# Two-layer ViT tower: ordering of the query and key evacuation from PSUM, and the scratch write in layer norm

A Trainium2 kernel in raw Bass, reviewed for correctness before it was run.

## The reference

~~~python
import numpy as np
import jax
import jax.numpy as jnp
def _softmax(x, axis=-1):
    return jax.nn.softmax(x, axis=axis)
def _gelu(x):
    return jax.nn.gelu(x, approximate=True)
def _silu(x):
    return jax.nn.silu(x)
def _sigmoid(x):
    return jax.nn.sigmoid(x)
def _layernorm(x, axis=-1, eps=1e-05):
    m = jnp.mean(x, axis=axis, keepdims=True)
    v = jnp.var(x, axis=axis, keepdims=True)
    return (x - m) / jnp.sqrt(v + eps)
def _scatter_add(tgt, idx, src, axis=0):
    return tgt.at[idx].add(src)
def _segment_sum(src, seg, n):
    return jax.ops.segment_sum(src, seg, n)
kernel_name = 'mk_vit_tower_postln_d1_tok_img768_r4_76e0e3'
def setup_inputs(seed: int=0):
    np.random.seed(seed)
    _w = jnp.asarray
    def _rec_inputs():
        import jax
        import jax.numpy as jnp
        _rk = jax.random.key(seed)
        x = -9.25966e-05 + 0.999892 * jax.random.normal(jax.random.fold_in(_rk, 1), (64, 3, 112, 112), jnp.float32)
        return x
    x = _rec_inputs()
    def _L0_tok_setup():
        import jax, jax.numpy as jnp
        import numpy as np
        PATCH = 16
        EMBED = 192
        key = jax.random.key(seed)
        k1, k2 = jax.random.split(key)
        x = jax.random.normal(k1, (64, 3, 128, 96), dtype=jnp.float32)
        W = jax.random.normal(k2, (EMBED, 3 * PATCH * PATCH), dtype=jnp.float32) * (1.0 / np.sqrt(3 * PATCH * PATCH))
        return {'x': x, 'W': W}
    _L0_tok_all = _L0_tok_setup()
    _L0_tok_in = {k: v for k, v in _L0_tok_all.items() if k in ('W',)}
    del _L0_tok_all
    def _L0_attn_setup():
        import jax, jax.numpy as jnp
        import numpy as np
        N_HEAD = 12
        key = jax.random.key(seed)
        ks = jax.random.split(key, 6)
        B, T, C = (8, 256, 192)
        x = jax.random.normal(ks[0], (B, T, C), dtype=jnp.float32)
        w_attn = jax.random.normal(ks[1], (C, 3 * C), dtype=jnp.float32) * 0.02
        b_attn = jnp.zeros((3 * C,), dtype=jnp.float32)
        w_proj = jax.random.normal(ks[2], (C, C), dtype=jnp.float32) * 0.02
        b_proj = jnp.zeros((C,), dtype=jnp.float32)
        rel_emb = jax.random.normal(ks[3], (2 * 256 - 1, C // N_HEAD), dtype=jnp.float32) * 0.02
        return {'x': x, 'w_attn': w_attn, 'b_attn': b_attn, 'w_proj': w_proj, 'b_proj': b_proj, 'rel_emb': rel_emb}
    _L0_attn_all = _L0_attn_setup()
    _L0_attn_in = {k: v for k, v in _L0_attn_all.items() if k in ('w_attn', 'b_attn', 'w_proj', 'b_proj', 'rel_emb')}
    del _L0_attn_all
    def _L0_ffn_setup():
        import jax, jax.numpy as jnp
        import numpy as np
        DIM = 192
        NUM_HEADS = 12
        HEAD_DIM = DIM // NUM_HEADS
        SCALE = HEAD_DIM ** (-0.5)
        NUM_EXPERTS = 8
        RANK = 16
        ALPHA = 32
        TOPK = 2
        SCALING = ALPHA / RANK
        B, S = (8, 256)
        key = jax.random.key(seed)
        ks = jax.random.split(key, 12)
        d, e, r = (DIM, NUM_EXPERTS, RANK)
        inp = {'x': jax.random.normal(ks[0], (B, S, d), jnp.float32), 'Wg': jax.random.normal(ks[1], (e, d), jnp.float32) * 0.02, 'bg': jax.random.normal(ks[2], (e,), jnp.float32) * 0.02, 'Wqkv': jax.random.normal(ks[3], (3 * d, d), jnp.float32) * 0.02, 'bqkv': jax.random.normal(ks[4], (3 * d,), jnp.float32) * 0.02, 'Wproj': jax.random.normal(ks[5], (d, d), jnp.float32) * 0.02, 'bproj': jax.random.normal(ks[6], (d,), jnp.float32) * 0.02, 'A': jax.random.normal(ks[7], (e, r, d), jnp.float32) * 0.05, 'ba': jax.random.normal(ks[8], (e, r), jnp.float32) * 0.02, 'Bm': jax.random.normal(ks[9], (e, 3 * d, r), jnp.float32) * 0.05, 'bb': jax.random.normal(ks[10], (e, 3 * d), jnp.float32) * 0.02}
        return inp
    _L0_ffn_all = _L0_ffn_setup()
    _L0_ffn_in = {k: v for k, v in _L0_ffn_all.items() if k in ('Wg', 'bg', 'Wqkv', 'bqkv', 'Wproj', 'bproj', 'A', 'ba', 'Bm', 'bb')}
    del _L0_ffn_all
    return {'x': x, 'L0_tok_W': _L0_tok_in['W'], 'L0_attn_w_attn': _L0_attn_in['w_attn'], 'L0_attn_b_attn': _L0_attn_in['b_attn'], 'L0_attn_w_proj': _L0_attn_in['w_proj'], 'L0_attn_b_proj': _L0_attn_in['b_proj'], 'L0_attn_rel_emb': _L0_attn_in['rel_emb'], 'L0_ffn_Wg': _L0_ffn_in['Wg'], 'L0_ffn_bg': _L0_ffn_in['bg'], 'L0_ffn_Wqkv': _L0_ffn_in['Wqkv'], 'L0_ffn_bqkv': _L0_ffn_in['bqkv'], 'L0_ffn_Wproj': _L0_ffn_in['Wproj'], 'L0_ffn_bproj': _L0_ffn_in['bproj'], 'L0_ffn_A': _L0_ffn_in['A'], 'L0_ffn_ba': _L0_ffn_in['ba'], 'L0_ffn_Bm': _L0_ffn_in['Bm'], 'L0_ffn_bb': _L0_ffn_in['bb']}
def reference(x, L0_tok_W, L0_attn_w_attn, L0_attn_b_attn, L0_attn_w_proj, L0_attn_b_proj, L0_attn_rel_emb, L0_ffn_Wg, L0_ffn_bg, L0_ffn_Wqkv, L0_ffn_bqkv, L0_ffn_Wproj, L0_ffn_bproj, L0_ffn_A, L0_ffn_ba, L0_ffn_Bm, L0_ffn_bb):
    import jax
    import jax.numpy as jnp
    def _L0_tok_ref(x, W):
        import jax, jax.numpy as jnp
        import numpy as np
        PATCH = 16
        EMBED = 192
        B, C, H, Wd = x.shape
        p = PATCH
        hp, wp = (H // p, Wd // p)
        patches = x.reshape(B, C, hp, p, wp, p).transpose(0, 1, 2, 4, 3, 5)
        patches = patches.reshape(B, C, hp * wp, p, p).transpose(0, 2, 1, 3, 4)
        patches = patches.reshape(B, hp * wp, C * p * p)
        return jnp.einsum('bnd,ed->bne', patches, W)
    def _L0_attn_ref(x, w_attn, b_attn, w_proj, b_proj, rel_emb):
        import jax, jax.numpy as jnp
        import numpy as np
        N_HEAD = 12
        b, t, c = x.shape
        h = N_HEAD
        d = c // h
        scale = d ** (-0.5)
        qkv = x @ w_attn + b_attn
        q, k, v = jnp.split(qkv, 3, axis=-1)
        split_heads = lambda z: z.reshape(b, t, h, d).transpose(0, 2, 1, 3)
        q, k, v = map(split_heads, (q, k, v))
        q = q * scale
        scores = jnp.einsum('bhid,bhjd->bhij', q, k)
        rel = rel_emb[:t]
        rel = jnp.concatenate([jnp.zeros_like(rel[:1]), rel], axis=0)[:-1]
        scores = scores + jnp.einsum('bhid,jd->bhij', q, rel)
        causal = jnp.tril(jnp.ones((t, t), dtype=bool))
        scores = jnp.where(causal, scores, -jnp.inf)
        probs = jax.nn.softmax(scores, axis=-1)
        y = jnp.einsum('bhij,bhjd->bhid', probs, v)
        y = y.transpose(0, 2, 1, 3).reshape(b, t, c)
        return y @ w_proj + b_proj
    def _L0_ffn_ref(x, Wg, bg, Wqkv, bqkv, Wproj, bproj, A, ba, Bm, bb):
        import jax, jax.numpy as jnp
        import numpy as np
        DIM = 192
        NUM_HEADS = 12
        HEAD_DIM = DIM // NUM_HEADS
        SCALE = HEAD_DIM ** (-0.5)
        NUM_EXPERTS = 8
        RANK = 16
        ALPHA = 32
        TOPK = 2
        SCALING = ALPHA / RANK
        B, S = (8, 256)
        b, s, d = x.shape
        t = b * s
        xf = x.reshape(t, d)
        probs = jax.nn.softmax(xf @ Wg.T + bg, axis=-1)
        top_w, top_idx = jax.lax.top_k(probs, TOPK)
        combine = jnp.zeros((t, NUM_EXPERTS), x.dtype).at[jnp.arange(t)[:, None], top_idx].add(top_w)
        h = jnp.einsum('td,erd->ter', xf, A) + ba
        hw = h * combine[:, :, None]
        delta = jnp.einsum('ter,eor->to', hw, Bm) + combine @ bb
        delta = delta * SCALING
        qkv = xf @ Wqkv.T + bqkv + delta
        qkv = qkv.reshape(b, s, 3, NUM_HEADS, HEAD_DIM)
        qkv = jnp.transpose(qkv, (2, 0, 3, 1, 4))
        q, k, v = (qkv[0], qkv[1], qkv[2])
        attn = jax.nn.softmax(jnp.einsum('bhsd,bhtd->bhst', q, k) * SCALE, axis=-1)
        out = jnp.einsum('bhst,bhtd->bhsd', attn, v)
        out = jnp.transpose(out, (0, 2, 1, 3)).reshape(b, s, d)
        return out @ Wproj.T + bproj
    h = _L0_tok_ref(x, L0_tok_W)
    h = _layernorm(h + _L0_attn_ref(h, L0_attn_w_attn, L0_attn_b_attn, L0_attn_w_proj, L0_attn_b_proj, L0_attn_rel_emb), axis=-1)
    h = _layernorm(h + _L0_ffn_ref(h, L0_ffn_Wg, L0_ffn_bg, L0_ffn_Wqkv, L0_ffn_bqkv, L0_ffn_Wproj, L0_ffn_bproj, L0_ffn_A, L0_ffn_ba, L0_ffn_Bm, L0_ffn_bb), axis=-1)
    return h
_drawn_inputs = setup_inputs
def setup_inputs(seed=0):
    import zlib
    import numpy as np
    out = dict(_drawn_inputs(seed))
    spreads = {'L0_attn_b_attn': (0.0, 0.267), 'L0_attn_b_proj': (0.0, 0.1)}
    factors = {'L0_attn_rel_emb': 8.0,
     'L0_ffn_Wg': 8.0,
     'L0_ffn_bg': 8.0,
     'L0_ffn_Wqkv': 3.971,
     'L0_ffn_bqkv': 8.0,
     'L0_ffn_Wproj': 3.498,
     'L0_ffn_bproj': 21.832,
     'L0_ffn_A': 8.0,
     'L0_ffn_ba': 8.0,
     'L0_ffn_Bm': 8.0,
     'L0_ffn_bb': 8.0}
    for name, (base, spread) in spreads.items():
        noise = np.random.default_rng([zlib.crc32(name.encode()), seed]).standard_normal(out[name].shape)
        drawn = base * np.exp(spread * noise) if base else spread * noise
        out[name] = jnp.asarray(drawn.astype(out[name].dtype))
    for name, factor in factors.items():
        out[name] = (out[name] * factor).astype(out[name].dtype)
    return out
~~~

## The kernel before

This version failed with a data race:

~~~text
PsumBankConflict: PSUM bank conflict (core 0): Activation READ(ps) and the earlier DVE READ(ps) both use PSUM bank 0, partitions 0-31, and nothing orders them: the earlier instruction is DVE instruction #143 and engine Activation is only synchronized with DVE instructions through #142. Two engines may not access one 2048-byte PSUM bank within the same 32-partition quadrant at the same time, reads included and whether or not their bytes overlap (here partitions 0-95 on DVE and 0-95 on Activation): the bank is one single-ported RAM per partition and the hardware does not arbitrate. On trn2 the NEFF runs to completion and NRT reports TRAINIUM_NC_ERROR_TYPE_PSUM_COLLISION (NRT_EXEC_COMPLETED_WITH_ERR, code 1004), a colliding read can return corrupted data and a colliding Activation or DVE write is mostly dropped; measured for every pairing of a PE write, an Activation read or write and a DVE read or write in one block, clean across quadrants and across banks. Order the two with a semaphore wait, or put them on different banks. (neuron-cc's scheduler fences such pairs, in a pass concourse does not run; Tile serializes the accesses to each PSUM bank.)
Prior Instruction I-1829 : DVE TensorTensor wait:S[qk_done1]>=1 out=[dt.float32@kt1_set:[[196, 96], [1, 196]]] in=[dt.float32@ps_set+196:[[4096, 96], [1, 196]], dt.float32@relk_set:[[98, 96], [49, 2], [0, 2], [1, 49]]] op=AluOpType.add  update:S[k_ready1]++1
[cut]
~~~

~~~python
from contextlib import ExitStack
from types import SimpleNamespace
import concourse.bass as bass
from concourse import mybir
F32 = mybir.dt.float32
BF16 = mybir.dt.bfloat16
U32 = mybir.dt.uint32
ALU = mybir.AluOpType
ACT = mybir.ActivationFunctionType
AX = mybir.AxisListType
def build(nc, x, tok_w, w_attn, b_attn, w_proj, b_proj, rel_emb, wg, bg, wqkv, bqkv, wproj2, bproj2,
          lora_a, lora_ba, lora_b, lora_bb, out):
    NB, CH, HI, WI = x.shape
    E, PD = tok_w.shape
    PATCH = 16
    HP, WP = HI // PATCH, WI // PATCH
    S = HP * WP
    SEQ = 2
    T = SEQ * S
    TILES = NB // SEQ
    GB = 16
    GROUPS = NB // GB
    GT = GB // SEQ
    GP = HP * GB
    H = 12
    D = E // H
    C = E // 2
    HC = H // 2
    KX = PD // 128
    NE, R, _ = lora_a.shape
    ER = NE * R
    QKV = 3 * E
    PB = 64
    PP = PB + S
    PAIRS = H // 2
    SCALE = float(D) ** -0.5
    LORA_SCALE = 32 / R
    EPS = 1e-5
    NEG = -1e30
    assert PD == KX * 128 and S <= PB and D * 2 == 32 and ER == 128 and 6 * 98 == H * S
    with ExitStack() as ctx:
        def sb(name, shape, dt=F32):
            return ctx.enter_context(nc.sbuf_tensor(name, shape, dt))
        def sem(name):
            return ctx.enter_context(nc.semaphore(name))
        ps = ctx.enter_context(nc.psum_tensor("ps", [128, 8, 512], F32))
        ident = sb("ident", [128, 128])
        ident_bf = sb("ident_bf", [128, 128], BF16)
        causal = sb("causal", [128, HC * S], BF16)
        headmask = sb("headmask", [C, HC])
        iota8i = sb("iota8i", [PP, NE], mybir.dt.int32)
        iota8 = sb("iota8", [PP, NE])
        eps_col = sb("eps_col", [T, 1])
        two_rows = sb("two_rows", [1 + NE, 1])
        tokw_raw = sb("tokw_raw", [C, 2, PD])
        xr = sb("xr", [GP, CH * WP, PATCH * PATCH])
        xr_flat = xr[0:C].rearrange("p a b -> p (a b)")
        wqkv_raw = xr_flat[:, 0:6 * E].rearrange("p (m k) -> p m k", m=6)
        wproj_raw = xr_flat[:, 6 * E:8 * E].rearrange("p (m k) -> p m k", m=2)
        bm_raw = xr_flat[:, 8 * E:8 * E + 6 * ER].rearrange("p (m e r) -> p m e r", m=6, e=NE)
        a_raw = sb("a_raw", [ER, E])
        g_raw = sb("g_raw", [NE, E])
        b6_raw = sb("b6_raw", [6, C])
        rel_raw = sb("rel_raw", [S, HC, D])
        ext_raw = sb("ext_raw", [1 + NE, QKV])
        tokw = sb("tokw", [128, KX, E])
        w1 = sb("w1", [C, 2, QKV])
        p1 = sb("p1", [C + 1, 2, E])
        b6 = sb("b6", [C, 6])
        qbias = sb("qbias", [C, 2])
        relt = sb("relt", [C, S])
        relk = sb("relk", [C, 2, S])
        w2 = sb("w2", [C + 1 + NE, 2, QKV])
        b2 = sb("b2", [ER, QKV])
        p2 = sb("p2", [C + 1, 2, E])
        lora = sb("lora", [C + 1, 2, ER + NE])
        xb = [sb(f"xb{u}", [GP, CH, PATCH * WI]) for u in range(2)]
        xt = sb("xt", [128, KX, GB * S])
        hstage = [sb(f"hstage{u}", [T, E]) for u in range(2)]
        h_all = sb("h_all", [T, TILES * E])
        ht_all = sb("ht_all", [C, TILES * 2 * T])
        def layer(n, bank):
            L = SimpleNamespace(n=n, bq=bank, bm=bank + 1, bs=bank + 2)
            L.ht = sb(f"ht{n}", [C + 1 + NE, 2, 128])
            L.qt = sb(f"qt{n}", [C, 2, T])
            L.kt = sb(f"kt{n}", [C, 2, T])
            L.kbd = sb(f"kbd{n}", [C, 2, SEQ, HC, S])
            L.vbd = sb(f"vbd{n}", [128, SEQ, E])
            L.mx = sb(f"mx{n}", [PP, H])
            L.p = sb(f"probs{n}", [PP, H, 64])
            L.sum = sb(f"sum{n}", [PP, H])
            L.rsum = sb(f"rsum{n}", [PP, H])
            L.pt = sb(f"pt{n}", [PP, PAIRS, PP])
            L.yt = sb(f"yt{n}", [C + 1, 2, T])
            L.res = sb(f"res{n}", [T, E])
            L.st = sb(f"st{n}", [T, 6])
            L.mv = sb(f"mv{n}", [T, 2])
            L.lnv = sb(f"lnv{n}", [T, 1])
            L.rstd = sb(f"rstd{n}", [T, 1])
            for name in ("ht_ready", "qk_done", "v_done", "q_ready", "k_ready", "kbd_ready", "v_ready",
                         "scores_done", "mx_ready", "sub_ready", "exp_ready", "sum_ready", "rsum_ready",
                         "p_ready", "ptr_done", "pt_ready_a", "pt_ready_b", "pv_done", "yt_ready",
                         "proj_done", "res_ready", "st_ready", "mv_ready", "lnv_ready", "rstd_ready", "ln_ready"):
                setattr_(L, name, sem(f"{name}{n}"))
            return L
        def setattr_(ns, name, value):
            ns.__dict__[name] = value
        L1 = layer(1, 0)
        L2 = layer(2, 4)
        h1s = sb("h1s", [T, E])
        o_sb = sb("o_sb", [T, E])
        hwt = sb("hwt", [ER, 128])
        nmax = sb("nmax", [PP, 1])
        ex = sb("ex", [PP, NE])
        esum = sb("esum", [PP, 1])
        resum = sb("resum", [PP, 1])
        top8 = sb("top8", [PP, 8])
        idx8 = sb("idx8", [PP, 8], U32)
        idxf = sb("idxf", [PP, 2])
        en = sb("en", [PP, NE])
        pick0 = sb("pick0", [PP, NE])
        pick1 = sb("pick1", [PP, NE])
        comb = sb("comb", [PP, 1 + NE])
        hw = sb("hw", [PP, ER])
        tokw_loaded = sem("tokw_loaded")
        weights_loaded = sem("weights_loaded")
        x_loaded = [sem(f"x_loaded{u}") for u in range(2)]
        rel_zeroed = sem("rel_zeroed")
        pool_step = sem("pool_step")
        consts_ready = sem("consts_ready")
        dve_consts = sem("dve_consts")
        prep_tr = sem("prep_tr")
        prep_act = sem("prep_act")
        prep_dve = sem("prep_dve")
        prep_extra = sem("prep_extra")
        xr_ready = sem("xr_ready")
        xtr_done = sem("xtr_done")
        xt_act = sem("xt_act")
        xt_dve = sem("xt_dve")
        emb_done = sem("emb_done")
        hstage_ready = sem("hstage_ready")
        htr_done = sem("htr_done")
        htall_ready = sem("htall_ready")
        hall_ready = sem("hall_ready")
        tr2_done = sem("tr2_done")
        lora_done = sem("lora_done")
        nmax_ready = sem("nmax_ready")
        ex_ready = sem("ex_ready")
        router_step = sem("router_step")
        hw_ready = sem("hw_ready")
        hwtr_done = sem("hwtr_done")
        hwt_ready = sem("hwt_ready")
        h1_kept = sem("h1_kept")
        out_stored = sem("out_stored")
        W_DMAS = 27
        prep = []
        for half in range(2):
            for k in range(0, KX, 3):
                prep.append(([(tokw_raw[:, half, (k + j) * 128:(k + j + 1) * 128], j * C) for j in range(3)],
                             128, 3 * C, tokw[:, k:k + 3, half * C:(half + 1) * C], 1.0))
        TOK_PREP = len(prep)
        for kc in range(2):
            for m in range(0, 6, 3):
                prep.append(([(wqkv_raw[:, m + j, kc * C:(kc + 1) * C], j * C) for j in range(3)],
                             C, 3 * C, w2[0:C, kc, m * C:(m + 3) * C], 1.0))
        for m in range(0, 6, 3):
            prep.append(([(bm_raw[:, m + j, :, :].rearrange("p e r -> p (e r)"), j * C) for j in range(3)],
                         ER, 3 * C, b2[:, m * C:(m + 3) * C], LORA_SCALE))
        for kc in range(2):
            prep.append(([(wproj_raw[:, j, kc * C:(kc + 1) * C], j * C) for j in range(2)],
                         C, 2 * C, p2[0:C, kc, :], 1.0))
            prep.append(([(a_raw[:, kc * C:(kc + 1) * C], 0), (g_raw[:, kc * C:(kc + 1) * C], ER)],
                         C, ER + NE, lora[0:C, kc, :], 1.0))
        prep.append(([(b6_raw[:, :], 0)], C, 6, b6[:, :], 1.0))
        prep.append(([(rel_raw[:, :, :].rearrange("p h d -> p (h d)"), 0)], C, S, relt[:, :], 1.0))
        N_PREP = len(prep)
        XE = 2 * WP
        def run(eng, iteration):
            for i in range(3):
                iteration(i, lambda s, i=i: i >= s)
            with eng.Fori(3, TILES) as i:
                iteration(i, lambda s: True)
            for i in range(TILES, TILES + 3):
                iteration(i, lambda s, i=i: i - s < TILES)
        def at(eng, semaphore, n):
            if not (isinstance(n, int) and n <= 0):
                eng.wait_ge(semaphore, n)
        block = ctx.enter_context(nc.Block())
        @block.sync
        def _(sp):
            def load_x(g):
                src = x[g * GB:(g + 1) * GB].rearrange("b c (h q) w -> h b c (q w)", q=PATCH)
                for hp in range(HP):
                    sp.dma_start(xb[g % 2][hp * GB:(hp + 1) * GB], src[hp]).then_inc(x_loaded[g % 2], 16)
            sp.dma_start(tokw_raw[:], tok_w.rearrange("(h p) k -> p h k", p=C)).then_inc(tokw_loaded, 16)
            load_x(0)
            def load_w(dst, src):
                sp.dma_start(dst, src).then_inc(weights_loaded, 16)
            load_w(w1[:], w_attn.rearrange("(k p) n -> p k n", p=C))
            load_w(p1[0:C], w_proj.rearrange("(k p) n -> p k n", p=C))
            load_w(p1[C:C + 1, 0, :], b_proj.unsqueeze(0))
            load_w(b6_raw[:], b_attn.rearrange("(m p) -> m p", p=C))
            sp.wait_ge(rel_zeroed, 1)
            for h in range(HC):
                load_w(rel_raw[1:S, h, :], rel_emb[0:S - 1])
            load_w(wqkv_raw, wqkv.rearrange("(m p) k -> p m k", p=C))
            load_w(ext_raw[0:1], bqkv.unsqueeze(0))
            load_w(ext_raw[1:1 + NE], lora_bb)
            load_w(wproj_raw, wproj2.rearrange("(m p) k -> p m k", p=C))
            load_w(p2[C:C + 1, 0, :], bproj2.unsqueeze(0))
            load_w(a_raw[:], lora_a.rearrange("e r k -> (e r) k"))
            load_w(g_raw[:], wg)
            load_w(lora[C:C + 1, 0, 0:ER], lora_ba.rearrange("e r -> (e r)").unsqueeze(0))
            load_w(lora[C:C + 1, 0, ER:ER + NE], bg.unsqueeze(0))
            for e in range(NE):
                load_w(bm_raw[:, :, e, :], lora_b[e].rearrange("(m p) r -> p m r", p=C))
            load_x(1)
            for g in range(2, GROUPS):
                sp.wait_ge(xr_ready, CH * (g - 1))
                load_x(g)
            out_rows = out.rearrange("b n e -> (b n) e")
            with sp.Fori(0, TILES) as t:
                sp.wait_ge(L2.ln_ready, t + 1)
                sp.dma_start(out_rows[bass.ds(t * T, T)], o_sb[:]).then_inc(out_stored, 16)
            sp.wait_ge(out_stored, 16 * TILES)
        @block.gpsimd
        def _(pool):
            steps = [0]
            def step(ins):
                steps[0] += 1
                ins.then_inc(pool_step, 1)
                pool.wait_ge(pool_step, steps[0])
            nc.gpsimd.memset(rel_raw[:], 0.0).then_inc(rel_zeroed, 1)
            step(nc.gpsimd.memset(ident[:], 0.0))
            step(nc.gpsimd.affine_select(out=ident[:], in_=ident[:], compare_op=ALU.not_equal, fill=1.0,
                                         base=0, pattern=[[-1, 128]], channel_multiplier=1))
            step(nc.gpsimd.tensor_copy(ident_bf[:], ident[:]))
            step(nc.gpsimd.memset(causal[:], 0.0))
            cz = causal[:].rearrange("p (h j) -> p h j", h=HC)
            for p0 in (0, PB):
                step(nc.gpsimd.affine_select(out=cz[p0:p0 + 64], in_=cz[p0:p0 + 64], compare_op=ALU.is_ge, fill=NEG,
                                             base=0, pattern=[[0, HC], [-1, S]], channel_multiplier=1))
            step(nc.gpsimd.memset(headmask[:], 1.0))
            step(nc.gpsimd.affine_select(out=headmask[:], in_=headmask[:], compare_op=ALU.is_ge, fill=0.0,
                                         base=0, pattern=[[-D, HC]], channel_multiplier=1))
            step(nc.gpsimd.affine_select(out=headmask[:], in_=headmask[:], compare_op=ALU.is_ge, fill=0.0,
                                         base=D - 1, pattern=[[D, HC]], channel_multiplier=-1))
            step(nc.gpsimd.iota(iota8i[:], pattern=[[1, NE]], base=0, channel_multiplier=0))
            step(nc.gpsimd.tensor_copy(iota8[:], iota8i[:]))
            for L in (L1, L2):
                step(nc.gpsimd.memset(L.ht[:], 0.0))
                step(nc.gpsimd.memset(L.vbd[:], 0.0))
                step(nc.gpsimd.memset(L.p[:], 0.0))
                step(nc.gpsimd.memset(L.yt[C:C + 1], 1.0))
            step(nc.gpsimd.memset(eps_col[:], EPS))
            step(nc.gpsimd.memset(hwt[:], 0.0))
            step(nc.gpsimd.memset(L2.ht[C:C + 1 + NE], 1.0))
            nc.gpsimd.memset(comb[:], 1.0).then_inc(consts_ready, 1)
            with pool.Fori(0, GROUPS) as g:
                for k in range(GT):
                    pool.wait_ge(hstage_ready, g * GT + (k + 1))
                    nc.gpsimd.tensor_copy(h_all[:, bass.ds(g * (GT * E) + k * E, E)],
                                          hstage[k % 2][:]).then_inc(hall_ready, 1)
            def take_input(t):
                if not (isinstance(t, int) and t == 0):
                    pool.wait_ge(L1.v_done, t)
                nc.gpsimd.tensor_copy(
                    L1.ht[0:C].rearrange("p c (s q) -> p c s q", s=2)[:, :, :, 0:S],
                    ht_all[:, bass.ds(t * (2 * T), 2 * T)].rearrange("p (c s j) -> p c s j", c=2, s=SEQ),
                ).then_inc(L1.ht_ready, 1)
            def block_diagonal(L, t):
                pool.wait_ge(L.k_ready, t + 1)
                if not (isinstance(t, int) and t == 0):
                    pool.wait_ge(L.scores_done, t)
                for c in range(2):
                    last = nc.gpsimd.tensor_tensor(
                        L.kbd[:, c],
                        L.kt[:, c, :].rearrange("p (s j) -> p s j", s=SEQ)[:, :, None, :].to_broadcast([C, SEQ, HC, S]),
                        headmask[:, None, :, None].to_broadcast([C, SEQ, HC, S]), ALU.mult)
                last.then_inc(L.kbd_ready, 1)
            def iteration(i, live):
                if live(0):
                    take_input(i)
                    block_diagonal(L1, i)
                if live(2):
                    block_diagonal(L2, i - 2)
            pool.wait_ge(htall_ready, TILES)
            run(pool, iteration)
        @block.tensor
        def _(pe):
            pe.wait_ge(consts_ready, 1)
            pe.wait_ge(tokw_loaded, 16)
            for n, (parts, rows, cols, dst, scale) in enumerate(prep):
                if n == TOK_PREP:
                    pe.wait_ge(weights_loaded, 16 * W_DMAS)
                if n >= 8:
                    pe.wait_ge(prep_act if n % 2 == 0 else prep_dve, (n - 8) // 2 + 1)
                for src, col in parts:
                    k = src.shape[0]
                    last = nc.tensor.transpose(ps[0:rows, n % 8, col:col + (cols if len(parts) == 1 else k)],
                                               src, ident[0:k, 0:k])
                last.then_inc(prep_tr, 1)
            pe.wait_ge(prep_act, (N_PREP + 1) // 2)
            pe.wait_ge(prep_dve, N_PREP // 2)
            def htranspose(n, k):
                pe.wait_ge(hstage_ready, n + 1)
                pe.wait_ge(htall_ready, (n - 1) if k >= 1 else n)
                for c in range(2):
                    last = nc.tensor.transpose(ps[0:C, 6 + k % 2, c * T:(c + 1) * T],
                                               hstage[k % 2][:, c * C:(c + 1) * C], ident[0:T, 0:T])
                last.then_inc(htr_done, 1)
            with pe.Fori(0, GROUPS // 2) as gg:
                for u in range(2):
                    pe.wait_ge(xr_ready, gg * (2 * CH) + (u + 1) * CH)
                    for n in range(XE):
                        w, half = n // 2, n % 2
                        if n >= 4:
                            pe.wait_ge(xt_act if n % 2 == 0 else xt_dve,
                                       gg * XE + (u * WP + (n - 4) // 2 + 1))
                        for j in range(3):
                            k = half * 3 + j
                            last = nc.tensor.transpose(
                                ps[:, n % 4, j * GP:(j + 1) * GP],
                                xr[:, (k // 2) * WP + w, (k % 2) * 128:(k % 2) * 128 + 128], ident[0:GP, 0:GP])
                        last.then_inc(xtr_done, 1)
                    pe.wait_ge(xt_act, gg * XE + (u + 1) * WP)
                    pe.wait_ge(xt_dve, gg * XE + (u + 1) * WP)
                    for k in range(GT):
                        n = gg * (2 * GT) + (u * GT + k)
                        pe.wait_ge(hstage_ready, (n - 1) if k >= 1 else n)
                        for kx in range(KX):
                            last = nc.tensor.matmul(ps[0:T, 4 + k % 2, 0:E], xt[:, kx, k * T:(k + 1) * T],
                                                    tokw[:, kx, :], start=(kx == 0), stop=(kx == KX - 1))
                        last.then_inc(emb_done, 1)
                        if k >= 1:
                            htranspose(gg * (2 * GT) + (u * GT + k - 1), k - 1)
                    htranspose(gg * (2 * GT) + (u * GT + GT - 1), GT - 1)
            pe.wait_ge(htall_ready, TILES)
            def scores(L, t):
                at(pe, L.q_ready, t + 1)
                at(pe, L.kbd_ready, t + 1)
                at(pe, L.res_ready, t)
                for c in range(2):
                    if L is L1:
                        nc.tensor.matmul(ps[:, L.bs + c, 0:HC * S], ident_bf[:], causal[:], start=True, stop=False)
                    for s in range(SEQ):
                        last = nc.tensor.matmul(ps[s * PB:s * PB + S, L.bs + c, 0:HC * S],
                                                L.qt[:, c, s * S:(s + 1) * S],
                                                L.kbd[:, c, s].rearrange("p h j -> p (h j)"),
                                                start=(L is L2), stop=True)
                last.then_inc(L.scores_done, 1)
            def project(L, chunks, w_of, t):
                at(pe, L.q_ready, t)
                at(pe, L.k_ready, t)
                for m in range(4):
                    for n, (k, src) in enumerate(chunks):
                        last = nc.tensor.matmul(
                            ps[0:C, L.bq, m * T:(m + 1) * T], w_of(n)[0:k, m * C:(m + 1) * C],
                            src.rearrange("p (s q) -> p s q", s=2)[:, :, 0:S],
                            start=(n == 0), stop=(n == len(chunks) - 1))
                last.then_inc(L.qk_done, 1)
                at(pe, L.v_ready, t)
                for n, (k, src) in enumerate(chunks):
                    last = nc.tensor.matmul(ps[0:PP, L.bm, 0:E], src[:, 0:PP], w_of(n)[0:k, 2 * E:3 * E],
                                            start=(n == 0), stop=(n == len(chunks) - 1))
                last.then_inc(L.v_done, 1)
            def transpose_probs(L, t):
                at(pe, L.p_ready, t + 1)
                pf = L.p[:].rearrange("p h j -> p (h j)")
                for g in range(PAIRS):
                    last = nc.tensor.transpose(ps[0:PP, L.bs + g // 3, (g % 3) * PP:(g % 3 + 1) * PP],
                                               pf[:, g * 128:g * 128 + PP], ident[0:PP, 0:PP])
                last.then_inc(L.ptr_done, 1)
            def weigh_values(L, t):
                at(pe, L.pt_ready_a, t + 1)
                at(pe, L.pt_ready_b, t + 1)
                at(pe, L.v_ready, t + 1)
                for g in range(PAIRS):
                    for s in range(SEQ):
                        last = nc.tensor.matmul(
                            ps[32 * (g % 3):32 * (g % 3) + 32, L.bs, (g // 3) * T + s * S:(g // 3) * T + (s + 1) * S],
                            L.vbd[0:PP, s, 32 * g:32 * g + 32], L.pt[:, g, s * PB:s * PB + S],
                            start=True, stop=True)
                last.then_inc(L.pv_done, 1)
            def out_project(L, w, t):
                at(pe, L.yt_ready, t + 1)
                for c, k in ((0, C + 1), (1, C)):
                    last = nc.tensor.matmul(ps[0:T, L.bs + 1, 0:E], L.yt[0:k, c, :], w[0:k, c, :],
                                            start=(c == 0), stop=(c == 1))
                last.then_inc(L.proj_done, 1)
            def transpose_h1(t):
                at(pe, L1.ln_ready, t + 1)
                at(pe, L2.v_ready, t)
                for c in range(2):
                    last = nc.tensor.transpose(ps[0:C, L2.bm, c * T:(c + 1) * T], h1s[:, c * C:(c + 1) * C],
                                               ident[0:T, 0:T])
                last.then_inc(tr2_done, 1)
            def route(t):
                at(pe, L2.ht_ready, t + 1)
                for c, k in ((0, C + 1), (1, C)):
                    last = nc.tensor.matmul(ps[0:PP, L2.bm, 0:ER + NE], L2.ht[0:k, c, 0:PP],
                                            lora[0:k, c, :], start=(c == 0), stop=(c == 1))
                last.then_inc(lora_done, 1)
            def transpose_hw(t):
                at(pe, hw_ready, t + 1)
                nc.tensor.transpose(ps[0:1 + NE, L2.bm, 128:128 + PP], comb[:], ident[0:PP, 0:PP])
                nc.tensor.transpose(ps[0:ER, L2.bm, 0:PP], hw[:], ident[0:PP, 0:PP]).then_inc(hwtr_done, 1)
            chunks1 = [(C, L1.ht[0:C, 0, :]), (C, L1.ht[0:C, 1, :])]
            chunks2 = [(C + 1 + NE, L2.ht[:, 0, :]), (C, L2.ht[0:C, 1, :]), (ER, hwt[:, :])]
            w_of1 = lambda n: w1[:, n, :]
            w_of2 = lambda n: b2[:, :] if n == 2 else w2[:, n, :]
            for c in range(2):
                last = nc.tensor.matmul(ps[:, L2.bs + c, 0:HC * S], ident_bf[:], causal[:], start=True, stop=True)
            def iteration(i, live):
                a, b, c, d = i, i - 1, i - 2, i - 3
                if live(1):
                    scores(L1, b)
                if live(3):
                    scores(L2, d)
                if live(2):
                    transpose_h1(c)
                if live(0):
                    at(pe, L1.ht_ready, a + 1)
                    project(L1, chunks1, w_of1, a)
                if live(2):
                    route(c)
                if live(1):
                    transpose_probs(L1, b)
                    weigh_values(L1, b)
                if live(2):
                    transpose_hw(c)
                if live(3):
                    transpose_probs(L2, d)
                if live(1):
                    out_project(L1, p1, b)
                if live(2):
                    at(pe, hwt_ready, c + 1)
                    project(L2, chunks2, w_of2, c)
                if live(3):
                    weigh_values(L2, d)
                    out_project(L2, p2, d)
            run(pe, iteration)
        xt_view = xt[:].rearrange("p k (b h w) -> p k h b w", b=GB, h=HP)
        @block.scalar
        def _(act):
            nc.scalar.preload_act_table_set("natural_log_exp_and_others")
            act.wait_ge(consts_ready, 1)
            for n, (parts, rows, cols, dst, scale) in enumerate(prep):
                if n % 2 == 0:
                    act.wait_ge(prep_tr, n + 1)
                    src = ps[0:rows, n % 8, 0:cols]
                    if len(dst.shape) == 3:
                        src = src.rearrange("p (a b) -> p a b", a=dst.shape[1])
                    nc.scalar.activation(dst, src, ACT.Copy, scale=scale).then_inc(prep_act, 1)
            with act.Fori(0, GROUPS) as g:
                act.wait_ge(emb_done, g * GT)
                for w in range(WP):
                    act.wait_ge(xtr_done, g * XE + (2 * w + 1))
                    for j in range(3):
                        last = nc.scalar.copy(
                            xt_view[:, j, :, :, w],
                            ps[:, (2 * w) % 4, j * GP:(j + 1) * GP].rearrange("p (h b) -> p h b", h=HP))
                    last.then_inc(xt_act, 1)
                for k in range(GT):
                    act.wait_ge(emb_done, g * GT + (k + 1))
                    if k >= 1:
                        act.wait_ge(htr_done, g * GT + (k - 1))
                        act.wait_ge(hall_ready, g * GT + (k - 1))
                    else:
                        act.wait_ge(htr_done, g * GT)
                        act.wait_ge(hall_ready, g * GT)
                    nc.scalar.copy(hstage[k % 2][:], ps[0:T, 4 + k % 2, 0:E]).then_inc(hstage_ready, 1)
            def exponent(L, t):
                at(act, L.sub_ready, t + 1)
                nc.scalar.activation(L.p[:, :, 0:S], L.p[:, :, 0:S], ACT.Exp).then_inc(L.exp_ready, 1)
            def take_q(L, t):
                at(act, L.qk_done, t + 1)
                at(act, L.scores_done, t)
                if L is L1:
                    for c in range(2):
                        last = nc.scalar.activation(L.qt[:, c, :], ps[0:C, L.bq, c * T:(c + 1) * T],
                                                    ACT.Identity, scale=SCALE, bias=qbias[:, c:c + 1])
                else:
                    last = nc.scalar.activation(L.qt[:].rearrange("p c t -> p (c t)"), ps[0:C, L.bq, 0:2 * T],
                                                ACT.Copy, scale=SCALE)
                last.then_inc(L.q_ready, 1)
            def take_v(L, t):
                at(act, L.v_done, t + 1)
                at(act, L.pv_done, t)
                src = ps[:, L.bm, 0:E].rearrange("p (g e d) -> p g e d", g=PAIRS, e=2)
                for s in range(SEQ):
                    dst = L.vbd[:, s, :].rearrange("p (g e d) -> p g e d", g=PAIRS, e=2)
                    for e in range(2):
                        last = nc.scalar.copy(dst[e * PB:e * PB + S, :, e, :], src[s * PB:s * PB + S, :, e, :])
                last.then_inc(L.v_ready, 1)
            def take_pt(L, t):
                at(act, L.ptr_done, t + 1)
                nc.scalar.copy(L.pt[:, 0:3, :].rearrange("p g i -> p (g i)"),
                               ps[0:PP, L.bs, 0:3 * PP]).then_inc(L.pt_ready_a, 1)
            def take_y(L, t):
                at(act, L.pv_done, t + 1)
                at(act, L.proj_done, t)
                if L is L1:
                    for c in range(2):
                        last = nc.scalar.activation(L.yt[0:C, c, :], ps[0:C, L.bs, c * T:(c + 1) * T],
                                                    ACT.Identity, bias=b6[:, 4 + c:5 + c])
                else:
                    last = nc.scalar.copy(L.yt[0:C].rearrange("p c t -> p (c t)"), ps[0:C, L.bs, 0:2 * T])
                last.then_inc(L.yt_ready, 1)
            def take_h1(t):
                at(act, tr2_done, t + 1)
                at(act, L2.v_done, t)
                nc.scalar.copy(L2.ht[0:C].rearrange("p c (s q) -> p c s q", s=2)[:, :, :, 0:S],
                               ps[0:C, L2.bm, 0:2 * T].rearrange("p (c s j) -> p c s j", c=2, s=SEQ)
                               ).then_inc(L2.ht_ready, 1)
            def router_exp(t):
                at(act, nmax_ready, t + 1)
                nc.scalar.activation(ex[:], ps[0:PP, L2.bm, ER:ER + NE], ACT.Exp, bias=nmax[:, 0:1],
                                     accum_out=esum[:, 0:1]).then_inc(ex_ready, 1)
            def take_hw(t):
                at(act, hwtr_done, t + 1)
                nc.scalar.copy(L2.ht[C:C + 1 + NE, 0, 0:PP], ps[0:1 + NE, L2.bm, 128:128 + PP])
                nc.scalar.copy(hwt[:, 0:PP], ps[0:ER, L2.bm, 0:PP]).then_inc(hwt_ready, 1)
            def inverse_deviation(L, t):
                at(act, L.mv_ready, t + 1)
                at(act, L.ln_ready, t)
                nc.scalar.activation(L.lnv[:], L.mv[:, 1:2], ACT.Ln, bias=eps_col[:, 0:1]).then_inc(L.lnv_ready, 1)
                at(act, L.lnv_ready, t + 1)
                nc.scalar.activation(L.rstd[:], L.lnv[:], ACT.Exp, scale=-0.5).then_inc(L.rstd_ready, 1)
            act.wait_ge(prep_extra, 1)
            def iteration(i, live):
                a, b, c, d = i, i - 1, i - 2, i - 3
                if live(1):
                    exponent(L1, b)
                if live(2):
                    take_h1(c)
                if live(0):
                    take_q(L1, a)
                if live(2):
                    router_exp(c)
                if live(1):
                    take_pt(L1, b)
                if live(3):
                    exponent(L2, d)
                if live(1):
                    take_y(L1, b)
                if live(2):
                    take_hw(c)
                if live(0):
                    take_v(L1, a)
                if live(3):
                    take_pt(L2, d)
                if live(1):
                    inverse_deviation(L1, b)
                if live(2):
                    take_q(L2, c)
                if live(3):
                    take_y(L2, d)
                if live(2):
                    take_v(L2, c)
                if live(3):
                    inverse_deviation(L2, d)
            run(act, iteration)
        @block.vector
        def _(dve):
            dve.wait_ge(consts_ready, 1)
            for n, (parts, rows, cols, dst, scale) in enumerate(prep):
                if n % 2 == 1:
                    dve.wait_ge(prep_tr, n + 1)
                    src = ps[0:rows, n % 8, 0:cols]
                    if len(dst.shape) == 3:
                        src = src.rearrange("p (a b) -> p a b", a=dst.shape[1])
                    if scale == 1.0:
                        last = nc.vector.tensor_copy(dst, src)
                    else:
                        last = nc.vector.tensor_scalar(dst, src, scale, None, ALU.mult)
                    last.then_inc(prep_dve, 1)
            dve.wait_ge(prep_dve, N_PREP // 2)
            dve.wait_ge(prep_act, (N_PREP + 1) // 2)
            for c in range(2):
                nc.vector.tensor_scalar(relk[:, c, :], relt[:], b6[:, 2 + c:3 + c], None, ALU.add)
            nc.vector.memset(two_rows[:], LORA_SCALE).then_inc(dve_consts, 1)
            dve.wait_ge(dve_consts, 1)
            nc.vector.memset(two_rows[0:1], 1.0).then_inc(dve_consts, 1)
            dve.wait_ge(dve_consts, 2)
            nc.vector.tensor_scalar(w2[C:C + 1 + NE, 0, :], ext_raw[:], two_rows[:, 0:1], None, ALU.mult)
            nc.vector.tensor_scalar(qbias[:], b6[:, 0:2], SCALE, None, ALU.mult).then_inc(prep_extra, 1)
            dve.wait_ge(prep_extra, 1)
            def regroup(u, loaded):
                dve.wait_ge(x_loaded[u], loaded)
                for ch in range(CH):
                    nc.vector.tensor_copy(
                        xr[:, ch * WP:(ch + 1) * WP, :].rearrange("p w (q v) -> p q w v", q=PATCH),
                        xb[u][:, ch, :].rearrange("p (q w v) -> p q w v", q=PATCH, w=WP)).then_inc(xr_ready, 1)
            with dve.Fori(0, GROUPS // 2) as gg:
                for u in range(2):
                    dve.wait_ge(emb_done, gg * (2 * GT) + u * GT)
                    regroup(u, gg * (16 * HP) + 16 * HP)
                    for w in range(WP):
                        dve.wait_ge(xtr_done, gg * (2 * XE) + (u * XE + 2 * w + 2))
                        for j in range(3):
                            last = nc.vector.tensor_copy(
                                xt_view[:, 3 + j, :, :, w],
                                ps[:, (2 * w + 1) % 4, j * GP:(j + 1) * GP].rearrange("p (h b) -> p h b", h=HP))
                        last.then_inc(xt_dve, 1)
                    for k in range(GT):
                        dve.wait_ge(htr_done, gg * (2 * GT) + (u * GT + k + 1))
                        nc.vector.tensor_copy(
                            ht_all[:, bass.ds(gg * (2 * GT * 2 * T) + (u * GT + k) * 2 * T, 2 * T)],
                            ps[0:C, 6 + k % 2, 0:2 * T]).then_inc(htall_ready, 1)
            dve.wait_ge(hall_ready, TILES)
            def score_view(L):
                return ps[0:PP, L.bs:L.bs + 2, 0:HC * S].rearrange("p b (h j) -> p b h j", h=HC)
            def probs_view(L):
                return L.p[:, :, 0:S].rearrange("p (b h) j -> p b h j", b=2)
            def subtract_max(L, t):
                at(dve, L.scores_done, t + 1)
                nc.vector.tensor_reduce(L.mx[:].rearrange("p (b h) -> p b h", b=2), score_view(L), AX.X,
                                        ALU.max).then_inc(L.mx_ready, 1)
                at(dve, L.mx_ready, t + 1)
                at(dve, L.ptr_done, t)
                nc.vector.tensor_tensor(
                    probs_view(L), score_view(L),
                    L.mx[:].rearrange("p (b h) -> p b h", b=2)[:, :, :, None].to_broadcast([PP, 2, HC, S]),
                    ALU.subtract).then_inc(L.sub_ready, 1)
            def normalise(L, t):
                at(dve, L.exp_ready, t + 1)
                nc.vector.tensor_reduce(L.sum[:], L.p[:, :, 0:S], AX.X, ALU.add).then_inc(L.sum_ready, 1)
                at(dve, L.sum_ready, t + 1)
                nc.vector.reciprocal(L.rsum[:], L.sum[:]).then_inc(L.rsum_ready, 1)
                at(dve, L.rsum_ready, t + 1)
                nc.vector.tensor_tensor(L.p[:, :, 0:S], L.p[:, :, 0:S],
                                        L.rsum[:, :, None].to_broadcast([PP, H, S]),
                                        ALU.mult).then_inc(L.p_ready, 1)
            def take_k(L, t):
                at(dve, L.qk_done, t + 1)
                at(dve, L.kbd_ready, t)
                src = ps[0:C, L.bq, 2 * T:4 * T].rearrange("p (c s j) -> p c s j", c=2, s=SEQ)
                if L is L1:
                    last = nc.vector.tensor_tensor(
                        L.kt[:].rearrange("p c (s j) -> p c s j", s=SEQ), src,
                        relk[:, :, None, :].to_broadcast([C, 2, SEQ, S]), ALU.add)
                else:
                    last = nc.vector.tensor_copy(L.kt[:].rearrange("p c (s j) -> p c s j", s=SEQ), src)
                last.then_inc(L.k_ready, 1)
            def take_pt(L, t):
                at(dve, L.ptr_done, t + 1)
                nc.vector.tensor_copy(L.pt[:, 3:6, :].rearrange("p g i -> p (g i)"),
                                      ps[0:PP, L.bs + 1, 0:3 * PP]).then_inc(L.pt_ready_b, 1)
            def layernorm(L, t):
                at(dve, L.proj_done, t + 1)
                if not (isinstance(t, int) and t == 0) and L is L2:
                    at(dve, h1_kept, t + 1)
                nc.vector.tensor_tensor(L.res[:], ps[0:T, L.bs + 1, 0:E], h_all[:, bass.ds(t * E, E)],
                                        ALU.add).then_inc(L.res_ready, 1)
                at(dve, L.res_ready, t + 1)
                nc.vector.bn_stats(L.st[:], L.res[:]).then_inc(L.st_ready, 1)
                at(dve, L.st_ready, t + 1)
                nc.vector.memset(L.mv[0:1, :], 0.0)
                nc.vector.bn_aggr(L.mv[:], L.st[:]).then_inc(L.mv_ready, 1)
                at(dve, L.rstd_ready, t + 1)
                if L is L1:
                    at(dve, tr2_done, t)
                    nc.vector.tensor_scalar(h1s[:], L.res[:], L.mv[:, 0:1], L.rstd[:, 0:1], ALU.subtract,
                                            ALU.mult).then_inc(L.ln_ready, 1)
                    nc.vector.tensor_scalar(h_all[:, bass.ds(t * E, E)], L.res[:], L.mv[:, 0:1], L.rstd[:, 0:1],
                                            ALU.subtract, ALU.mult).then_inc(h1_kept, 1)
                else:
                    at(dve, out_stored, t * 16)
                    nc.vector.tensor_scalar(o_sb[:], L.res[:], L.mv[:, 0:1], L.rstd[:, 0:1], ALU.subtract,
                                            ALU.mult).then_inc(L.ln_ready, 1)
            def router_max(t):
                at(dve, lora_done, t + 1)
                nc.vector.tensor_reduce(nmax[:], ps[0:PP, L2.bm, ER:ER + NE], AX.X, ALU.max,
                                        negate=True).then_inc(nmax_ready, 1)
            RS = 5
            def combine(t):
                def step(ins, k):
                    ins.then_inc(router_step, 1)
                    at(dve, router_step, t * RS + k)
                at(dve, ex_ready, t + 1)
                nc.vector.reciprocal(resum[:], esum[:])
                step(nc.vector.max(top8[:], ex[:]), 1)
                nc.vector.tensor_scalar(en[:], ex[:], resum[:, 0:1], None, ALU.mult)
                step(nc.vector.max_index(idx8[:], top8[:], ex[:]), 2)
                step(nc.vector.tensor_copy(idxf[:], idx8[:, 0:2]), 3)
                nc.vector.scalar_tensor_tensor(out=pick0[:], in0=iota8[:], scalar=idxf[:, 0:1], in1=en[:],
                                               op0=ALU.is_equal, op1=ALU.mult)
                step(nc.vector.scalar_tensor_tensor(out=pick1[:], in0=iota8[:], scalar=idxf[:, 1:2], in1=en[:],
                                                    op0=ALU.is_equal, op1=ALU.mult), 4)
                step(nc.vector.tensor_tensor(comb[:, 1:1 + NE], pick0[:], pick1[:], ALU.add), 5)
                nc.vector.tensor_tensor(
                    hw[:].rearrange("p (e r) -> p e r", e=NE),
                    ps[0:PP, L2.bm, 0:ER].rearrange("p (e r) -> p e r", e=NE),
                    comb[:, 1:1 + NE][:, :, None].to_broadcast([PP, NE, R]), ALU.mult).then_inc(hw_ready, 1)
            def iteration(i, live):
                a, b, c, d = i, i - 1, i - 2, i - 3
                if live(1):
                    subtract_max(L1, b)
                    normalise(L1, b)
                if live(0):
                    take_k(L1, a)
                if live(3):
                    subtract_max(L2, d)
                if live(2):
                    router_max(c)
                if live(1):
                    take_pt(L1, b)
                if live(2):
                    combine(c)
                if live(3):
                    normalise(L2, d)
                if live(1):
                    layernorm(L1, b)
                if live(3):
                    take_pt(L2, d)
                if live(2):
                    take_k(L2, c)
                if live(3):
                    layernorm(L2, d)
            run(dve, iteration)
_INS = ['x', 'L0_tok_W', 'L0_attn_w_attn', 'L0_attn_b_attn', 'L0_attn_w_proj', 'L0_attn_b_proj', 'L0_attn_rel_emb',
        'L0_ffn_Wg', 'L0_ffn_bg', 'L0_ffn_Wqkv', 'L0_ffn_bqkv', 'L0_ffn_Wproj', 'L0_ffn_bproj', 'L0_ffn_A',
        'L0_ffn_ba', 'L0_ffn_Bm', 'L0_ffn_bb']
_OUT = ((64, 49, 192), 'float32')
def kernel(**inputs):
    import numpy as _np
    import concourse.bacc as _bacc
    from concourse import mybir as _mybir
    from concourse.bass_utils import run_bass_kernel_spmd as _run
    nc = _bacc.Bacc("TRN2", target_bir_lowering=False, num_devices=1)
    arrays, args = {}, []
    for name in _INS:
        a = _np.ascontiguousarray(inputs[name])
        arrays[f"in_{name}"] = a
        args.append(nc.dram_tensor(f"in_{name}", a.shape, _mybir.dt.from_np(a.dtype), kind="ExternalInput").ap())
    args.append(nc.dram_tensor("out_0", _OUT[0], _mybir.dt.from_np(_np.dtype(_OUT[1])), kind="ExternalOutput").ap())
    build(nc, *args)
    r = _run(nc, [arrays], core_ids=[0])
    return r.results[0]["out_0"]
~~~

## The change

The kernel embeds image patches, then runs a causal attention layer and a LoRA-MoE attention layer as one software pipeline over 32 two-image tiles, with hand-placed semaphores on all engines. This revision makes the Vector engine take the key half of the projection bank only after the Scalar engine has finished the query half, so the two never read that PSUM bank at once. It also sends the small memset inside layer norm to its own one-element buffer, leaving `mv` to `bn_aggr` alone.

~~~diff
--- before.py
+++ after.py
@@ -93,8 +93,9 @@
             L.pt = sb(f"pt{n}", [PP, PAIRS, PP])
             L.yt = sb(f"yt{n}", [C + 1, 2, T])
             L.res = sb(f"res{n}", [T, E])
             L.st = sb(f"st{n}", [T, 6])
+            L.pad = sb(f"pad{n}", [1, 1])
             L.mv = sb(f"mv{n}", [T, 2])
             L.lnv = sb(f"lnv{n}", [T, 1])
             L.rstd = sb(f"rstd{n}", [T, 1])
             for name in ("ht_ready", "qk_done", "v_done", "q_ready", "k_ready", "kbd_ready", "v_ready",
@@ -632,9 +633,9 @@
                 nc.vector.tensor_tensor(L.p[:, :, 0:S], L.p[:, :, 0:S],
                                         L.rsum[:, :, None].to_broadcast([PP, H, S]),
                                         ALU.mult).then_inc(L.p_ready, 1)
             def take_k(L, t):
-                at(dve, L.qk_done, t + 1)
+                at(dve, L.q_ready, t + 1)
                 at(dve, L.kbd_ready, t)
                 src = ps[0:C, L.bq, 2 * T:4 * T].rearrange("p (c s j) -> p c s j", c=2, s=SEQ)
                 if L is L1:
                     last = nc.vector.tensor_tensor(
@@ -655,9 +656,9 @@
                                         ALU.add).then_inc(L.res_ready, 1)
                 at(dve, L.res_ready, t + 1)
                 nc.vector.bn_stats(L.st[:], L.res[:]).then_inc(L.st_ready, 1)
                 at(dve, L.st_ready, t + 1)
-                nc.vector.memset(L.mv[0:1, :], 0.0)
+                nc.vector.memset(L.pad[:], 0.0)
                 nc.vector.bn_aggr(L.mv[:], L.st[:]).then_inc(L.mv_ready, 1)
                 at(dve, L.rstd_ready, t + 1)
                 if L is L1:
                     at(dve, tr2_done, t)
~~~

## The check

The check is the build for the chip, then a run in the instruction-level simulator with its race detector on. The run must end, and the outputs must be finite and agree with the reference within bounds. The ways it can end:

A. it passes
B. a data race: two accesses to the same memory (SBUF, PSUM or DRAM) that nothing orders, a PSUM bank conflict among them
C. a semaphore race: a wait that different increments can meet, or an increment or clear that is not ordered with a wait and can change what the wait sees
D. deadlock or hang: instructions wait on each other for ever, whether the build finds the cycle, the simulator stops, or the run times out
E. NaN or inf turns up in an output or on the way
F. wrong values: finite, but they differ from the reference by more than the check allows
G. a read of memory that was never written or still holds another tile's data, or an access out of bounds
H. the build refuses the kernel: no space, an operand or instruction that the hardware rules do not allow, or a check of the builder such as low-precision accumulation
I. the chip stops the program with an error

## The review, before the run

The old conflict reached `take_k` in the main loop, after DVE had passed `hall_ready`. The preparation and embedding phases therefore ran clean up to there. The main loop needs the full trace.

**Projection banks 0 and 4.** PE writes, ACT reads columns 0:196, DVE reads 196:392. The PSUM page of the Trainium skill says two engine reads of one bank and quadrant collide even on disjoint columns. `at(dve, L.q_ready, t + 1)` now puts the DVE read after the ACT read, and `q_ready` itself follows `qk_done`. The next `project` waits for both `q_ready` and `k_ready` at t, so no later ACT read can overtake DVE.

**Deadlock from the new wait.**
- L1: ACT reaches `take_q(L1,a)` after `exponent(L1,b)` and `take_h1(c)`. These need `sub_ready`, which DVE gives before `take_k`, and `tr2_done`, whose PE inputs are from the previous trip. `project(L1,a)` needs only trip a-1 results and Pool's `take_input`.
- L2: `take_q(L2,c)` follows `inverse_deviation(L1,b)`. Its `mv_ready` comes from `layernorm(L1,b)`, earlier in DVE order. PE's `project(L2,c)` needs `hwt_ready`, also earlier.
- No cycle appears. The head (i = 0..2) and tail (i = 32..34) keep the same order with stages dropped.

**Bank 5, the busiest.** The chain is `transpose_h1`, `take_h1`, `route`, `router_max`, `router_exp`, the `hw` multiply, `transpose_hw`, `take_hw`, V projection, `take_v`. Its links are `tr2_done`, `ht_ready`, `lora_done`, `nmax_ready`, `ex_ready`, `hw_ready`, `hwtr_done`, `hwt_ready`, `v_done`, and `v_ready` into the next trip. Every link is a wait.

**Banks 2/3 and 6/7.** `transpose_probs` waits for `p_ready`, after DVE's score reads. ACT's `take_pt` uses bank `bs` and DVE's uses `bs + 1`. `weigh_values` waits for both `pt_ready` flags and `out_project` for `yt_ready`. The next `scores` waits for `res_ready`. Bank 1 has only PE and ACT, closed by `v_done` and `v_ready`.

**Scratch memset.** `pad` is never read. The following `bn_aggr` raises `mv_ready`, ACT waits for it, and DVE waits for `rstd_ready`, so successive memsets are ordered. `mv` now has one writer per trip. Two 4-byte tensors fit: the allocations total about 203 KB against about 213 KB usable.

**SBUF reuse.**
- `qt`, `kt`, `kbd`: `scores_done` and `kbd_ready` guard rewriting.
- `p` is guarded by `ptr_done`; `vbd` by `pv_done`; `yt` by `proj_done`; `h1s` by `tr2_done`; `o_sb` by `out_stored`, with one store in flight.
- L1 `rstd` is also read by the `h_all` write after `ln_ready`. The next ACT write waits for a later `mv_ready`, behind that read in DVE order.
- `h_all` between layers is covered by `h1_kept`.
- `router_step` rises 5 per tile, matching `RS = 5`. Same-engine chains in `combine` wait on it.

**Counts.** `W_DMAS` is 4+6+1+2+1+1+2+2+8 = 27. `out_stored` ends at 512.

**Uninitialised rows.** Score rows 49–63 are read. L1's full causal matmul writes them; L2's initial causal matmul seeds them and later contents are finite. Columns 49–63 of `p` and rows 49–63 of `vbd` are zero from the memsets.

**Accumulation.** L1's causal matmul starts the bank and the score matmuls add with `start=False`. Other groups in one bank run one after another, so a later start clears bits but no needed partial sum.

**Numerics.** The scaled query bias, shifted relative embedding, deferred value bias, LoRA factor 2 and top-2 router match the reference. Rstd as exp(-0.5·ln(var+eps)) is accurate enough.

**Least trust.** `affine_select` on `cz[p0:p0 + 64]` uses `base=0` for both halves. That is right only if the partition index counts from the slice; otherwise the second image loses its causal mask. Symmetric use of `base=0` suggests slice-relative counting, but no line proves it. Next is the main loop beyond the old stopping point, never yet simulated.

A 0.76, B 0.08, C 0.02, D 0.03, E 0.01, F 0.06, G 0.02, H 0.01, I 0.01

Forecast: A.

## The result

The version passed the check.

## Why

**The place where the earlier version stopped.** The tool text names a DVE TensorTensor that waits for `S[qk_done1]>=1` and updates `S[k_ready1]`. That is the L1 branch of `take_k`. DVE executes 8 prep evacuations, 6 constant instructions and 4 × (3 + 21 + 8) = 128 embedding instructions first, 142 in all. If the tool numbers executed instructions this way, #143 is `take_k(L1, 0)`, the first DVE instruction of the pipeline. At tile 0 `take_q` and `take_k` both waited only for `qk_done`, so nothing ordered their reads of the two halves of bank 0.

**What orders them now.** `take_k` has `at(dve, L.q_ready, t + 1)`, and `q_ready` is raised by the last ACT read of that bank. Both sides count one per tile. In the other direction, `project` has `at(pe, L.q_ready, t)` and `at(pe, L.k_ready, t)`. PE therefore cannot refill the bank, nor ACT read it again, until DVE has finished. L2 uses the same functions on bank 4.

**Why the new wait closes no cycle.**
- On ACT, `take_q(L1, a)` stands directly before `router_exp(c)`.
- On DVE, `take_k(L1, a)` stands before `router_max(c)`, which raises `nmax_ready`.
- Had `take_q(L1, a)` come after `router_exp(c)`, ACT would wait for `nmax_ready` while DVE, earlier in its own order, waited for `q_ready`. From the trip where both stages are live, that is a deadlock (not run).
- For L2, `take_q(L2, c)` stands before `inverse_deviation(L2, d)`, which needs `layernorm(L2, d)`. On DVE that comes after `take_k(L2, c)`, so the reverse order on ACT would deadlock too (not run).

**Bank 5.** DVE and ACT both read the router output. `nmax_ready` puts `router_exp` after `router_max`, and `at(dve, ex_ready, t + 1)` puts the `hw` multiply after `router_exp`. Without the second wait, nothing would order the multiply's read of bank 5 against ACT's, the same kind of conflict (not run).

**Banks 2/3 and 6/7.** ACT's `take_pt` reads `L.bs` and DVE's reads `L.bs + 1`, so the two may overlap. `weigh_values` waits for `pt_ready_a` and `pt_ready_b`. The next `scores` waits for `res_ready`, which lies behind `yt_ready` and `proj_done`.

**The memset.** `L.pad` is never read, and `mv` now has `bn_aggr` as its only writer. Successive `pad` writes are separated by the `rstd_ready` wait. The earlier run stopped before any `layernorm`, so it does not show whether the unordered pair of writes to `mv` would have been reported.

**Values.** In L1 the causal matmul opens each score bank, and the score matmuls add with `start=(L is L2)`, which is false there. With `start=True` they would overwrite the mask. In L2, score rows 49–63 are seeded by the causal matmuls before the loop, so the full-height DVE reads find written bytes.

**What the evidence does not settle.** The pass covers both edits together, so it does not show that the `pad` edit was needed. It agrees with `affine_select` on `cz[p0:p0 + 64]` counting partitions from the slice, but the size of the allowed error is not shown.

## On a chip

The PSUM page of the Trainium skill says a chip does not arbitrate a bank shared by two engines, so freedom from collisions rests on the semaphore chain in the code, which the detector checked. The ScalarE page measures `Exp` errors of up to 165 ULP on the chip for inputs in [1,2); whether the simulator evaluates the same tables, and whether the chip counts partitions in `affine_select` the same way, nothing shown tells.

## The review in hindsight

The review was right, and two steps decided it. It closed the reported pair in both directions: the new `q_ready` wait holds DVE back, and "The next `project` waits for both `q_ready` and `k_ready` at t" holds back the following ACT read.

It then asked what ACT must finish before each `take_q`, and found that none of the inputs it named depends on anything DVE issues after the matching `take_k`. That is the check a wait from one in-order engine to another needs.

It also carried the bank search past the old stopping point to bank 5, where the same DVE and ACT pairing occurs and was already ordered.

Its remark that the earlier phases "ran clean up to there" was stated without numbers. The count of 142 DVE instructions before #143 supports it, if the tool numbers executed instructions that way. The doubt about `base=0` in `affine_select` was fairly labelled as unproven by any line. No real flaw stands out.

## What to carry to other kernels

When two engines drain different columns of one PSUM bank, a shared wait on the producer orders neither against the other. Make one wait for the other's completion, and check that the next refill waits for both. After adding such a wait, list what the signalling engine must finish first in its own program order, and make sure none of it comes, directly or through another engine, from code after the new wait. A first conflict report shows nothing about code beyond its stopping point, so search the other banks for the same pairing.
